# Interleaving the first two node chunks of each ODE step across the PE, ScalarE and VectorE schedules

A Trainium2 kernel in raw Bass, reviewed for correctness before it was run.

## The reference

~~~python
import numpy as np
import jax
import jax.numpy as jnp
def _softmax(x, axis=-1):
    return jax.nn.softmax(x, axis=axis)
def _gelu(x):
    return jax.nn.gelu(x, approximate=True)
def _silu(x):
    return jax.nn.silu(x)
def _sigmoid(x):
    return jax.nn.sigmoid(x)
def _layernorm(x, axis=-1, eps=1e-05):
    m = jnp.mean(x, axis=axis, keepdims=True)
    v = jnp.var(x, axis=axis, keepdims=True)
    return (x - m) / jnp.sqrt(v + eps)
def _scatter_add(tgt, idx, src, axis=0):
    return tgt.at[idx].add(src)
def _segment_sum(src, seg, n):
    return jax.ops.segment_sum(src, seg, n)
kernel_name = 'mk_gnn_preln_d2_gnn_r32_c5fe02'
def setup_inputs(seed: int=0):
    np.random.seed(seed)
    _w = jnp.asarray
    def _rec_inputs():
        import jax
        import jax.numpy as jnp
        _gk = jax.random.key(seed)
        x = -0.0003713 + 1 * jax.random.normal(jax.random.fold_in(_gk, 1), (3125, 128), jnp.float32)
        src = jax.random.randint(jax.random.fold_in(_gk, 2), (50000,), 0, 3125, jnp.int32)
        dst = jnp.minimum((3125 * jax.random.uniform(jax.random.fold_in(_gk, 3), (50000,)) ** 2.0).astype(jnp.int32), 99999)
        _o = jnp.argsort(dst, stable=True)
        src = src[_o]
        dst = dst[_o]
        return (x, src, dst)
    x, src, dst = _rec_inputs()
    def _L0_gnn_setup():
        import jax, jax.numpy as jnp
        import numpy as np
        N_NODES = 3125
        N_EDGES = 20000
        IN_FEATS = 128
        OUT_FEATS = 128
        key = jax.random.key(seed)
        k1, k2, k3, k4, k5 = jax.random.split(key, 5)
        feature = jax.random.normal(k1, (N_NODES, IN_FEATS), dtype=jnp.float32)
        src = jax.random.randint(k2, (N_EDGES,), 0, N_NODES, dtype=jnp.int64)
        dst = jax.random.randint(k3, (N_EDGES,), 0, N_NODES, dtype=jnp.int64)
        bound = 1.0 / np.sqrt(IN_FEATS)
        W = jax.random.uniform(k4, (OUT_FEATS, IN_FEATS), minval=-bound, maxval=bound, dtype=jnp.float32)
        b = jax.random.uniform(k5, (OUT_FEATS,), minval=-bound, maxval=bound, dtype=jnp.float32)
        return {'feature': feature, 'src': src, 'dst': dst, 'W': W, 'b': b}
    _L0_gnn_all = _L0_gnn_setup()
    _L0_gnn_in = {k: v for k, v in _L0_gnn_all.items() if k in ('W', 'b')}
    del _L0_gnn_all
    def _L1_gnn_setup():
        import jax, jax.numpy as jnp
        import numpy as np
        N_NODES = 50000
        N_EDGES = 25000
        IN_DIM = 128
        HID = 128
        TIME = 6.0
        STEPS = 12
        key = jax.random.key(seed)
        ks = jax.random.split(key, 8)
        gat_out = jax.random.normal(ks[0], (N_NODES, IN_DIM), dtype=jnp.float32)
        edge_index = jax.random.randint(ks[1], (2, N_EDGES), 0, N_NODES, dtype=jnp.int64)
        W_in = jax.random.normal(ks[2], (IN_DIM, HID), dtype=jnp.float32) * (1.0 / np.sqrt(IN_DIM))
        b_in = jnp.zeros((HID,), dtype=jnp.float32)
        W1 = jax.random.normal(ks[3], (HID, 2 * HID), dtype=jnp.float32) * (1.0 / np.sqrt(HID))
        b1 = jnp.zeros((2 * HID,), dtype=jnp.float32)
        W2 = jax.random.normal(ks[4], (2 * HID, HID), dtype=jnp.float32) * (1.0 / np.sqrt(2 * HID))
        b2 = jnp.zeros((HID,), dtype=jnp.float32)
        clearance = jnp.full((1,), 0.1, dtype=jnp.float32)
        return {'gat_out': gat_out, 'edge_index': edge_index, 'W_in': W_in, 'b_in': b_in, 'W1': W1, 'b1': b1, 'W2': W2, 'b2': b2, 'clearance': clearance}
    _L1_gnn_all = _L1_gnn_setup()
    _L1_gnn_in = {k: v for k, v in _L1_gnn_all.items() if k in ('W_in', 'b_in', 'W1', 'b1', 'W2', 'b2', 'clearance')}
    del _L1_gnn_all
    return {'x': x, 'src': src, 'dst': dst, 'L0_gnn_W': _L0_gnn_in['W'], 'L0_gnn_b': _L0_gnn_in['b'], 'L1_gnn_W_in': _L1_gnn_in['W_in'], 'L1_gnn_b_in': _L1_gnn_in['b_in'], 'L1_gnn_W1': _L1_gnn_in['W1'], 'L1_gnn_b1': _L1_gnn_in['b1'], 'L1_gnn_W2': _L1_gnn_in['W2'], 'L1_gnn_b2': _L1_gnn_in['b2'], 'L1_gnn_clearance': _L1_gnn_in['clearance']}
def reference(x, src, dst, L0_gnn_W, L0_gnn_b, L1_gnn_W_in, L1_gnn_b_in, L1_gnn_W1, L1_gnn_b1, L1_gnn_W2, L1_gnn_b2, L1_gnn_clearance):
    import jax
    import jax.numpy as jnp
    def _L0_gnn_ref(feature, src, dst, W, b):
        import jax, jax.numpy as jnp
        import numpy as np
        N_NODES = 3125
        N_EDGES = 20000
        IN_FEATS = 128
        OUT_FEATS = 128
        msgs = feature[src]
        h = jax.ops.segment_sum(msgs, dst, num_segments=N_NODES)
        return h @ W.T + b
    def _L1_gnn_ref(gat_out, edge_index, W_in, b_in, W1, b1, W2, b2, clearance):
        import jax, jax.numpy as jnp
        import numpy as np
        N_NODES = 50000
        N_EDGES = 25000
        IN_DIM = 128
        HID = 128
        TIME = 6.0
        STEPS = 12
        N = gat_out.shape[0]
        dt = TIME / STEPS
        src, dst = (edge_index[0], edge_index[1])
        h = jnp.tanh(gat_out @ W_in + b_in)
        deg = jax.ops.segment_sum(jnp.ones((src.shape[0],), dtype=h.dtype), dst, num_segments=N)
        deg = jnp.clip(deg, 1.0, None)[:, None]
        decay = jax.nn.relu(clearance)
        def step(h, _):
            agg = jax.ops.segment_sum(h[src], dst, num_segments=N) / deg
            diff = jnp.tanh(jax.nn.gelu(agg @ W1 + b1, approximate=False) @ W2 + b2)
            h = h + (diff - decay * h) * dt
            return (h, None)
        h, _ = jax.lax.scan(step, h, None, length=STEPS)
        return h
    edge_index = jnp.stack([src, dst])
    h = jnp.maximum(_layernorm(x, axis=-1), 0.0)
    x = x + _L0_gnn_ref(h, src, dst, L0_gnn_W, L0_gnn_b)
    h = jnp.maximum(_layernorm(x, axis=-1), 0.0)
    x = x + _L1_gnn_ref(h, edge_index, L1_gnn_W_in, L1_gnn_b_in, L1_gnn_W1, L1_gnn_b1, L1_gnn_W2, L1_gnn_b2, L1_gnn_clearance)
    return x
_drawn_inputs = setup_inputs
def setup_inputs(seed=0):
    import zlib
    import numpy as np
    out = dict(_drawn_inputs(seed))
    spreads = {'L1_gnn_b_in': (0.0, 0.1), 'L1_gnn_b1': (0.0, 0.1), 'L1_gnn_b2': (0.0, 0.1)}
    factors = {'L0_gnn_b': 6.317}
    for name, (base, spread) in spreads.items():
        noise = np.random.default_rng([zlib.crc32(name.encode()), seed]).standard_normal(out[name].shape)
        drawn = base * np.exp(spread * noise) if base else spread * noise
        out[name] = jnp.asarray(drawn.astype(out[name].dtype))
    for name, factor in factors.items():
        out[name] = (out[name] * factor).astype(out[name].dtype)
    return out
~~~

## The kernel before

This version passed the check below.

Parts that the change does not touch are left out, as marked.

~~~python
from contextlib import ExitStack
import concourse.bass as bass
from concourse import mybir
ALU = mybir.AluOpType
ACT = mybir.ActivationFunctionType
AX = mybir.AxisListType
F32 = mybir.dt.float32
F16 = mybir.dt.float16
I32 = mybir.dt.int32
P = 128
STEPS = 12
DT = 6.0 / STEPS
EPS = 1e-5
LN_SCALE = 2.0 ** 11
J = 7
CH = 512
GROUPS = 26
STEPS_1 = 8
STEPS_2 = GROUPS // 2
CLASSES = 32
TILES = (4, 3, 4, 3, 4, 3, 4)
ds = bass.ds
# ... lines 23 to 32 left out
def graph_layers_kernel(nc, x, src, dst, W0, b0, W_in, b_in, W1, b1, W2, b2, clearance, out):
    N, D = x.shape
    E = src.shape[0]
    HID = W1.shape[1]
    KT = sum(TILES)
    EC = 2 * STEPS_1 * GROUPS
    WJ = 448
    NP = J * WJ
    WC = NP // CLASSES
    NCH = len(TILES)
    PW = KT * 2 * D
    K0 = [sum(TILES[:c]) for c in range(NCH)]
    assert E <= P * EC and D == P and WC <= P and CLASSES * WC == NP and N <= NP and HID == 2 * D and NP <= KT * P and KT * P - NP < P
    rdeg_dram = nc.dram_tensor("rdeg_scratch", [NP], F32, kind="Internal").ap()
    w_max_dram = nc.dram_tensor("w_max_scratch", [P * 3], F32, kind="Internal").ap()
    x_dram = nc.dram_tensor("x_scratch", [P, KT * D], F32, kind="Internal").ap()
    x1_dram = nc.dram_tensor("x1_scratch", [P, KT * D], F32, kind="Internal").ap()
# ... lines 50 to 57 left out
    PIECES = [list(pieces(c)) for c in range(NCH)]
    def piece_rows(dram, piece):
        row, n, _, _ = piece
        return dram[ds(row, n, CLASSES), :]
    def piece_tile(tiles, piece):
        _, n, p, tile = piece
        return tiles[p:p + n, tile, :]
    with ExitStack() as ctx:
        def sb(name, shape, dt=F32):
            return ctx.enter_context(nc.sbuf_tensor(name, shape, dt))
        def sem(name):
            return ctx.enter_context(nc.semaphore(name))
# ... lines 70 to 93 left out
        psum = ctx.enter_context(nc.psum_tensor("psum", [P, 8, CH], F32))
# ... lines 95 to 157 left out
        def over_places(v, n):
            u = v.shape[1] // 2
            return v.rearrange("p (u o t) -> p u o t", o=1, t=2).broadcast_to([P, u, n, 2])
        def edge_rows(dram, tile):
            full = E // EC
            yield dram[0:full * EC].rearrange("(p c) -> p c", c=EC), tile[0:full, :]
# ... lines 164 to 181 left out
        N_XLOADS = sum(len(p) for p in PIECES)
        N_WLOADS = 9
        N_EDGES = 4
        PAD_SRC = -CLASSES * P * (KT + 1)
# ... lines 186 to 193 left out
        FLAGB = 4
        DEG = ps[J][:, 0:WJ]
        BANK_CLASSES = (5, 5, 5, 5, 4, 4, 4)
# ... lines 197 to 201 left out
        with nc.Block() as block:
            @block.sync
            def _(sp):
                sp.wait_ge(s_fill, 2)
                for dram, tile in ((src, src_i), (dst, dst_i)):
                    for part, rows_of_part in edge_rows(dram, tile):
                        sp.dma_start(rows_of_part, part).then_inc(s_edges, 16)
                sp.dma_start(w0_f32, W0).then_inc(s_w, 16)
# ... lines 210 to 315 left out
            def _(dve):
# ... lines 317 to 320 left out
                RE = 1.5 * 2.0 ** 23
                link(nc.vector.tensor_scalar(s_class, src_i, CLASSES - 1, None, ALU.bitwise_and))
                link(nc.vector.scalar_tensor_tensor(s_pos, s_class, float(CLASSES * WC - 1), src_i, ALU.mult, ALU.add))
                link(nc.vector.tensor_scalar(s_tile, s_pos, 1.0 / (CLASSES * P), -(P - 1) / (2.0 * P), ALU.mult, ALU.add))
# ... lines 325 to 330 left out
                link(nc.vector.scalar_tensor_tensor(s_low, k16, -float(CLASSES * P), s_pos, ALU.mult, ALU.add))
                link(nc.vector.tensor_scalar(d_class, dst_i, CLASSES - 1, None, ALU.bitwise_and))
                link(nc.vector.scalar_tensor_tensor(d_mid, d_class, -1.0, dst_i, ALU.mult, ALU.add))
                link(nc.vector.tensor_scalar(d_key, d_class, float(P), float(-CLASSES * P // 2), ALU.mult, ALU.add))
# ... lines 335 to 343 left out
                def own_counts(oh, steps, n, v, s_basec, s_v, s_prod):
                    dve.wait_ge(s_basec, 4)
                    def here(i):
                        return oh[:, i * n:(i + 1) * n]
                    def own(i):
                        wait(dve, s_v, min(i + 1, steps - 1))
# ... lines 350 to 380 left out
                link(nc.vector.tensor_scalar(stat[:, 0, 0:1], decay[:, 1:2], DT, 1.0, ALU.mult, ALU.add))
                link(nc.vector.tensor_scalar(stat[:, 0, 1:2], stat[:, 0, 0:1], -1.0, None, ALU.mult))
                link(nc.vector.tensor_tensor(stat[:, 0, 0:1], stat[:, 0, 0:1], stat[:, 0, 1:2], ALU.max))
                link(nc.vector.memset(bound[:, 0:1], 1.0))
                for t in range(STEPS):
                    link(nc.vector.tensor_scalar(bound[:, t + 1:t + 2], bound[:, t:t + 1], stat[:, 0, 0:1], DT,
                                                 ALU.mult, ALU.add))
                link(nc.vector.tensor_scalar(unscale[:, :].bitcast(I32), bound[:, :].bitcast(I32), 0x7F800000, None,
                                             ALU.bitwise_and))
                link(nc.vector.tensor_scalar(unscale[:, :], unscale[:, :], 2.0 ** -14, None, ALU.mult))
                link(nc.vector.reciprocal(scale[:, :], unscale[:, :]))
                newton = Chain(dve, s_cn)
# ... lines 393 to 395 left out
                newton(nc.vector.tensor_tensor(ln_tmp, ln_root, ln_tmp, ALU.add))
                newton(nc.vector.tensor_scalar(ln_tmp, ln_tmp, 0.5 / LN_SCALE, None, ALU.mult))
                newton(nc.vector.reciprocal(ln_inv, ln_tmp))
                nc.vector.tensor_tensor(ln_shift, ln_neg_mean, ln_inv, ALU.mult).then_inc(s_inv0, 1)
# ... lines 400 to 432 left out
                dve.wait_ge(s_flag, 3)
                nc.vector.tensor_scalar(flag_f16, flag, P - 0.5, None, ALU.is_gt).then_inc(s_flag, 1)
                dve.wait_ge(s_wmall, 16)
                small(nc.vector.tensor_reduce(w_max[:, 0:3], w_max_all.rearrange("p (q c) -> p c q", c=3), AX.X, ALU.max))
                small(nc.vector.tensor_reduce(w_max[:, 3:4], bound[:, :], AX.X, ALU.max))
                small(nc.vector.tensor_scalar(w_max[:, 4:5], w_max[:, 3:4], w_max[:, 0:1], float(D), ALU.mult, ALU.mult))
                small(nc.vector.tensor_tensor(w_max[:, 1:2], w_max[:, 1:2], w_max[:, 4:5], ALU.add))
                small(nc.vector.tensor_scalar(w_max[:, 0:3], w_max[:, 0:3], 2.0 ** -40, None, ALU.max))
                small(nc.vector.tensor_scalar(mlp_unscale[:, :].bitcast(I32), w_max[:, 0:3].bitcast(I32), 0x7F800000,
                                              None, ALU.bitwise_and))
                small(nc.vector.tensor_scalar(mlp_unscale[:, :], mlp_unscale[:, :], 2.0 ** -14, None, ALU.mult))
                small(nc.vector.reciprocal(mlp_scale[:, :], mlp_unscale[:, :]))
                small(nc.vector.tensor_scalar(gelu_scale[:, :], unscale[:, 0:STEPS], mlp_unscale[:, 0:1], None, ALU.mult))
                small(nc.vector.tensor_tensor(out_unscale[:, :], mlp_unscale[:, 1:2], mlp_unscale[:, 2:3], ALU.mult))
                for w, half, c in ((w1_f32, [v[:, :] for v in w1_half], 0), (w2_f32, [v[:, :, :] for v in w2_half], 2)):
                    small(nc.vector.tensor_scalar(half[0], w, mlp_scale[:, c:c + 1], None, ALU.mult))
                    small(nc.vector.scalar_tensor_tensor(half[1], w, mlp_scale[:, c:c + 1], half[0],
                                                         ALU.mult, ALU.subtract))
# ... lines 451 to 464 left out
            def _(pe):
# ... lines 466 to 468 left out
                def counts(oh, steps, n, banks, cut, s_oh, s_base):
                    for chain in range(2):
                        for half in range(2):
                            lo, hi = cut[half] * 2 * n, cut[half + 1] * 2 * n
                            out_bank = ps[banks[chain][half]][:, 0:hi - lo]
                            for i in range(steps):
                                if chain == 0 and half == 0:
                                    pe.wait_ge(s_oh, i + 1)
                                for ch in range(2):
                                    at = (2 * i + ch) * cut[2] * 2 * n
                                    last = nc.tensor.matmul(out_bank, tri, oh[:, at + lo:at + hi],
                                                            start=(i == 0 and ch == 0),
                                                            stop=(chain == 0 and i == steps - 1 and ch == 1))
                            if chain == 1:
                                for i in range(steps):
# ... lines 484 to 487 left out
                def ranks(oh, table, g, u, n, s_prod, s_rank):
# ... lines 489 to 494 left out
                    last.then_inc(s_rank, 1)
                def clear(table, n, before):
                    for g, (b, lo, hi) in enumerate(table):
                        before(b)
                        nc.tensor.matmul(ps[b][:, 0:(hi - lo) * n], eye, zeros[:, 0:(hi - lo) * n], start=True, stop=True)
                def place_rows(i, chain, item, u, at, ring, val, n, columns, table, s_used):
# ... lines 501 to 525 left out
                for g in range(len(RANK2)):
                    ranks(class_oh, RANK2, g, U2, CLASSES, q_prod, q_rank)
                clear(TAB2, 2 * CLASSES, lambda b: pe.wait_ge(q_basec, b) if b else None)
                pe.wait_ge(q_val, 4)
                for i in range(STEPS_2):
# ... lines 531 to 538 left out
                def degrees(k, j):
                    nc.tensor.matmul(DEG, sum_in_row[j], adj_block(k, j), start=False, stop=(k == KT - 1 and j == J - 1))
                pe.wait_ge(q_rankc, len(RANK2))
                nc.tensor.matmul(DEG, eye, zeros[:, 0:WJ], start=True, stop=False)
# ... lines 543 to 568 left out
        def overflowed(eng):
            return eng.If(eng.value_load(overflow[0:1, 0:1], min_val=0, max_val=1 << 30) > 0)
        with nc.Block() as block:
            @block.sync
            def _(sp):
                with overflowed(sp):
                    sp.wait_ge(g_fill, 2)
                    for dram, tile in ((src, src_g), (dst, dst_g)):
                        for part, rows_of_part in edge_rows(dram, tile):
                            sp.dma_start(rows_of_part, part).then_inc(g_edges, 16)
            @block.gpsimd
# ... lines 580 to 591 left out
            def _(dve):
                with overflowed(dve):
# ... lines 594 to 596 left out
                    for whole, pos in ((src_g, src_f), (dst_g, dst_f)):
                        link(nc.vector.tensor_scalar(class_g, whole, CLASSES - 1, None, ALU.bitwise_and))
                        link(nc.vector.scalar_tensor_tensor(pos, class_g, float(CLASSES * WC - 1), whole,
                                                            ALU.mult, ALU.add))
                        link(nc.vector.tensor_scalar(pos, pos, 1.0 / CLASSES, None, ALU.mult))
                    link(nc.vector.tensor_scalar(dst_f, dst_f, float(-(NP // 2)), None, ALU.add))
                    dve.sem_inc(s_evac, 1)
                    with dve.Fori(0, KT) as k:
                        with dve.Fori(0, EC) as c:
                            n = k * EC + c
                            dve.wait_ge(s_ohused, n + 1)
                            nc.vector.tensor_scalar(onehot_dst[:, ds((n % 2) * NP, NP)], iota_dst,
                                                    dst_f[:, ds(c, 1)], None, ALU.is_equal)
                            nc.vector.tensor_scalar(onehot_src[:, ds((n % 2) * P, P)], iota_g, src_f[:, ds(c, 1)],
                                                    None, ALU.is_equal).then_inc(s_oh, 1)
                        dve.wait_ge(s_oh, (k + 1) * EC)
                        nc.vector.tensor_scalar(src_f, src_f, float(-P), None, ALU.add).then_inc(s_rel, 1)
                        dve.wait_ge(s_rel, k + 1)
                        dve.wait_ge(s_ohused, 2 + (k + 1) * EC)
# ... lines 616 to 619 left out
            def _(pe):
                with overflowed(pe):
                    pe.sem_inc(s_ohused, 2)
                    def products(k, c, start, stop):
# ... lines 624 to 628 left out
                        last.then_inc(s_ohused, 1)
                        return last
                    with pe.Fori(0, KT) as k:
                        pe.wait_ge(s_evac, k + 1)
# ... lines 633 to 644 left out
        LAST = STEPS - 1
# ... lines 646 to 653 left out
        def cols(c):
            return slice(K0[c] * P, min((K0[c] + TILES[c]) * P, NP))
        def width(c):
            return min(TILES[c] * P, NP - K0[c] * P)
        def nodes(c):
            return TILES[c] * D
        def tiles_of(region, c):
            return region[:, K0[c] * D:(K0[c] + TILES[c]) * D]
        def half_tiles(t, c, h):
            v = parts[:, (t % 2) * PW + K0[c] * 2 * D:(t % 2) * PW + (K0[c] + TILES[c]) * 2 * D]
            return v.rearrange("p (a h d) -> p a h d", a=TILES[c], h=2)[:, :, h, :]
        def by_tile(v, c):
            return v.rearrange("p (a d) -> p a d", a=TILES[c])
        def row_over(row, c):
            return row.rearrange("p (o d) -> p o d", o=1).broadcast_to([P, TILES[c], D])
        HALVES = ((0, 0), (1, 0), (0, 1))
        s_degmax, s_rdeg, s_rdegout, s_rdegall = sem("s_degmax"), sem("s_rdeg"), sem("s_rdegout"), sem("s_rdegall")
        u_agg, u_sum, u_y, u_xin, u_add, u_x1, u_x1out, u_mean = (
            sem("u_agg"), sem("u_sum"), sem("u_y"), sem("u_xin"), sem("u_add"), sem("u_x1"), sem("u_x1out"), sem("u_mean"))
        u_sq, u_var, u_root, u_cf, u_inv, u_ln, u_lnt, u_lntc, u_in, u_pre, u_st, u_hi, u_lo = (
            sem("u_sq"), sem("u_var"), sem("u_root"), sem("u_cf"), sem("u_inv"), sem("u_ln"), sem("u_lnt"),
            sem("u_lntc"), sem("u_in"), sem("u_pre"), sem("u_st"), sem("u_hi"), sem("u_lo"))
        (t_agg, t_aggs, t_ahi, t_alo, t_hid, t_gelu, t_hhi, t_hlo, t_out, t_pre, t_tanh, t_cs, t_state, t_shi,
         t_parts, t_x1, t_fin, t_store) = (
            sem("t_agg"), sem("t_aggs"), sem("t_ahi"), sem("t_alo"), sem("t_hid"), sem("t_gelu"), sem("t_hhi"),
            sem("t_hlo"), sem("t_out"), sem("t_pre"), sem("t_tanh"), sem("t_cs"), sem("t_state"), sem("t_shi"),
            sem("t_parts"), sem("t_x1"), sem("t_fin"), sem("t_store"))
        Y, LNT, INB = ps[6], ps[7], ps[5]
        HIDB, OUTB = (ps[2], ps[3]), ps[4]
        def bank_of(n):
            return ps[n % 2]
        with nc.Block() as block:
            @block.sync
            def _(sp):
                for c in range(NCH):
                    wait(sp, u_add, c)
                    sp.dma_start(x_buf[:, 0:nodes(c)], tiles_of(x_dram, c)).then_inc(u_xin, 16)
                    if c == 0:
                        sp.wait_ge(s_rdeg, 1)
                        sp.dma_start(rdeg_dram.rearrange("(j m) -> j m", j=J), rdeg_rows).then_inc(s_rdegout, 16)
                        sp.wait_ge(s_rdegout, 16)
                        sp.dma_start(rdeg[:, :], rdeg_dram.rearrange("(a n) -> a n", a=1).broadcast_to([P, NP]))\
                            .then_inc(s_rdegall, 16)
                    sp.wait_ge(u_x1, c + 1)
                    sp.dma_start(tiles_of(x1_dram, c), x1_buf[:, 0:nodes(c)]).then_inc(u_x1out, 16)
                sp.wait_ge(u_x1out, 16 * NCH)
                sp.wait_ge(t_agg, LAST * NCH)
                sp.dma_start(x1_all, x1_dram[:, :]).then_inc(t_x1, 16)
                n = 0
                for c in range(NCH):
                    sp.wait_ge(t_fin, c + 1)
                    for piece in PIECES[c]:
                        sp.dma_start(piece_rows(out, piece), piece_tile(x1_all.rearrange("p (k d) -> p k d", k=KT), piece))\
                            .then_inc(t_store, 16)
                        n += 1
                sp.wait_ge(t_store, 16 * n)
            @block.tensor
            def _(pe):
                def aggregate(n, t, c, before=None, after=None):
                    for k in range(KT):
                        if before is not None:
                            before(k)
                        for h in range(2):
                            at = (t % 2) * PW + (2 * k + h) * D
                            last = nc.tensor.matmul(bank_of(n)[:, 0:width(c)], parts[:, at:at + D],
                                                    adj[:, k * NP + cols(c).start:k * NP + cols(c).stop],
                                                    start=(k == 0 and h == 0), stop=(k == KT - 1 and h == 1))
                        if after is not None:
                            after(k)
                    return last
                def product(c):
                    pe.wait_ge(u_sum, c + 1)
                    wait(pe, u_x1, c)
                    for i in range(TILES[c]):
                        last = nc.tensor.matmul(Y[:, i * D:(i + 1) * D], agg[:, i * P:(i + 1) * P], w0t,
                                                start=True, stop=True)
                    last.then_inc(u_y, 1)
                def normed_to_features(c):
                    pe.wait_ge(u_ln, c + 1)
                    wait(pe, u_lntc, c)
                    for i in range(TILES[c]):
                        last = nc.tensor.transpose(LNT[:, i * P:(i + 1) * P], normed[:, i * D:(i + 1) * D], ident[:, :])
                    last.then_inc(u_lnt, 1)
                def input_product(c):
                    pe.wait_ge(u_lntc, c + 1)
                    wait(pe, u_pre, c)
                    for i in range(TILES[c]):
                        last = nc.tensor.matmul(INB[:, i * D:(i + 1) * D], lnt_buf[:, i * P:(i + 1) * P], w_in,
                                                start=True, stop=True)
                    last.then_inc(u_in, 1)
                for c in range(NCH):
                    def after(k, c=c):
                        if c >= 1 and k == 2:
                            product(c - 1)
                        if c >= 2 and k == 4:
                            normed_to_features(c - 2)
                        if c >= 2 and k == 10:
                            input_product(c - 2)
                    wait(pe, u_sum, c - 1)
                    aggregate(c, 1, c, after=after).then_inc(u_agg, 1)
                def project_up(n, c):
                    pe.wait_ge(t_alo, n + 1)
                    wait(pe, t_gelu, 2 * n)
                    for half in range(2):
                        for i, (hw, ha) in enumerate(HALVES):
                            last = nc.tensor.matmul(HIDB[half][:, 0:width(c)], w1_half[hw][:, half * P:(half + 1) * P],
                                                    agg_half[ha][:, 0:width(c)], start=(i == 0), stop=(i == 2))
                        last.then_inc(t_hid, 1)
                def project_down(n, c):
                    wait(pe, t_pre, n)
                    pe.wait_ge(t_hlo, 2 * n + 2)
                    for a in range(TILES[c]):
                        for half in range(2):
                            for i, (hw, ha) in enumerate(HALVES):
                                last = nc.tensor.matmul(OUTB[:, a * D:(a + 1) * D], hid_half[half][ha][:, a * P:(a + 1) * P],
                                                        w2_half[hw][:, half, :], start=(half == 0 and i == 0),
                                                        stop=(half == 1 and i == 2))
                    last.then_inc(t_out, 1)
                UP = 5
                def down_at(c):
                    return 13 if c == 0 else 16 if c == NCH - 1 else 19
                for t in range(STEPS):
                    for c in range(NCH):
                        n = t * NCH + c
                        def before(k, t=t, c=c):
                            if c == 0 and k in K0:
                                if t == 0:
                                    pe.wait_ge(u_lo, K0.index(k) + 1)
                                else:
                                    pe.wait_ge(t_parts, (t - 1) * NCH + K0.index(k) + 1)
                        def after(k, n=n, c=c):
                            if n == 0:
                                if k == 2:
                                    product(NCH - 1)
                                if k == 4:
                                    normed_to_features(NCH - 2)
                                if k == 10:
                                    input_product(NCH - 2)
                                if k == K0[NCH - 1] - 1:
                                    normed_to_features(NCH - 1)
                                    input_product(NCH - 1)
                            else:
                                if k == UP:
                                    project_up(n - 1, (c - 1) % NCH)
                                if k == down_at(c):
                                    project_down(n - 1, (c - 1) % NCH)
                        if n < 2:
                            pe.wait_ge(u_sum, NCH - 1 + n)
                        else:
                            pe.wait_ge(t_aggs, n - 1)
                        aggregate(NCH + n, t, c, before, after).then_inc(t_agg, 1)
                project_up(STEPS * NCH - 1, NCH - 1)
                project_down(STEPS * NCH - 1, NCH - 1)
            @block.scalar
            def _(act):
                def features(c):
                    act.wait_ge(u_lnt, c + 1)
                    wait(act, u_in, c)
                    nc.scalar.activation(lnt_buf[:, 0:nodes(c)], LNT[:, 0:nodes(c)], ACT.Copy).then_inc(u_lntc, 1)
                def variance(c):
                    act.wait_ge(u_mean, c + 1)
                    for i in range(TILES[c]):
                        ins = nc.scalar.activation(squares[:, i * D:(i + 1) * D], x1_buf[:, i * D:(i + 1) * D], ACT.Square,
                                                   bias=stat[:, 1, i:i + 1], accum_out=stat[:, 2, i:i + 1])
                    ins.then_inc(u_sq, 1)
                    act.wait_ge(u_sq, c + 1)
                    nc.scalar.activation(stat[:, 3, 0:TILES[c]], stat[:, 2, 0:TILES[c]], ACT.Copy, scale=1.0 / D,
                                         bias=EPS).then_inc(u_var, 1)
                    act.wait_ge(u_var, c + 1)
                    nc.scalar.activation(stat[:, 4, 0:TILES[c]], stat[:, 3, 0:TILES[c]], ACT.Sqrt).then_inc(u_root, 1)
                def normalize(c):
                    act.wait_ge(u_inv, c + 1)
                    wait(act, u_lnt, c)
                    for i in range(TILES[c]):
                        ins = nc.scalar.activation(normed[:, i * D:(i + 1) * D], x1_buf[:, i * D:(i + 1) * D], ACT.Relu,
                                                   scale=stat[:, 5, i:i + 1], bias=stat[:, 6, i:i + 1])
                    ins.then_inc(u_ln, 1)
                def first_state(c):
                    act.wait_ge(u_pre, c + 1)
                    nc.scalar.activation(tiles_of(state, c), pre_buf[:, 0:nodes(c)], ACT.Tanh).then_inc(u_st, 1)
                for c in range(NCH):
                    if c >= 1:
                        features(c - 1)
                    variance(c)
                    if c >= 1:
                        first_state(c - 1)
                    normalize(c)
                features(NCH - 1)
                first_state(NCH - 1)
                def gelu(t, c):
                    n = t * NCH + c
                    for half in range(2):
                        act.wait_ge(t_hid, 2 * n + 1 + half)
                        wait(act, t_hlo, 2 * n - 1 + half)
                        nc.scalar.activation(hid[half][:, 0:width(c)], HIDB[half][:, 0:width(c)], ACT.Gelu,
                                             bias=b1_col[:, half:half + 1], scale=gelu_scale[:, t:t + 1]).then_inc(t_gelu, 1)
                def tanh(t, c):
                    act.wait_ge(t_pre, t * NCH + c + 1)
                    nc.scalar.activation(diff[:, 0:nodes(c)], diff[:, 0:nodes(c)], ACT.Tanh).then_inc(t_tanh, 1)
                for t in range(STEPS):
                    gelu(t, 0)
                    for c in range(1, NCH - 1):
                        tanh(t, c - 1)
                        gelu(t, c)
                    tanh(t, NCH - 2)
                    gelu(t, NCH - 1)
                    tanh(t, NCH - 1)
            @block.vector
            def _(dve):
                def residual(c):
                    n = nodes(c)
                    dve.wait_ge(u_agg, c + 1)
                    wait(dve, u_y, c)
                    nc.vector.tensor_scalar(agg[:, 0:width(c)], bank_of(c)[:, 0:width(c)], 1.0 / LN_SCALE, None, ALU.mult)\
                        .then_inc(u_sum, 1)
                    dve.wait_ge(u_y, c + 1)
                    dve.wait_ge(u_xin, 16 * (c + 1))
                    wait(dve, u_x1out, 16 * c)
                    wait(dve, u_ln, c)
                    nc.vector.tensor_tensor(x1_buf[:, 0:n], Y[:, 0:n], x_buf[:, 0:n], ALU.add).then_inc(u_add, 1)
                    dve.wait_ge(u_add, c + 1)
                    nc.vector.tensor_tensor(by_tile(x1_buf[:, 0:n], c), by_tile(x1_buf[:, 0:n], c), row_over(b0_row, c),
                                            ALU.add).then_inc(u_x1, 1)
                    dve.wait_ge(u_x1, c + 1)
                    link(nc.vector.tensor_reduce(stat[:, 0, 0:TILES[c]], by_tile(x1_buf[:, 0:n], c), AX.X, ALU.add))
                    nc.vector.tensor_scalar(stat[:, 1, 0:TILES[c]], stat[:, 0, 0:TILES[c]], -1.0 / D, None, ALU.mult)\
                        .then_inc(u_mean, 1)
                def add_bias(c):
                    dve.wait_ge(u_in, c + 1)
                    wait(dve, u_st, c)
                    nc.vector.tensor_tensor(by_tile(pre_buf[:, 0:nodes(c)], c), by_tile(INB[:, 0:nodes(c)], c),
                                            row_over(b_in_row, c), ALU.add).then_inc(u_pre, 1)
                def inverse_root(c):
# ... lines 887 to 890 left out
                    link(nc.vector.tensor_tensor(tmp, root, tmp, ALU.add))
                    link(nc.vector.tensor_scalar(tmp, tmp, 0.5, None, ALU.mult))
                    link(nc.vector.reciprocal(inv, tmp))
                    nc.vector.tensor_tensor(shift, neg_mean, inv, ALU.mult).then_inc(u_inv, 1)
                def first_halves(c):
                    dve.wait_ge(u_st, c + 1)
                    s = by_tile(tiles_of(state, c), c)
                    nc.vector.tensor_scalar(half_tiles(0, c, 0), s, scale[:, 0:1], None, ALU.mult).then_inc(u_hi, 1)
                    dve.wait_ge(u_hi, c + 1)
                    nc.vector.scalar_tensor_tensor(half_tiles(0, c, 1), s, scale[:, 0:1], half_tiles(0, c, 0),
                                                   ALU.mult, ALU.subtract).then_inc(u_lo, 1)
                link = Chain(dve, u_cf)
                nc.vector.tensor_scalar(rdeg_rows, DEG[0:J, :], 1.0, None, ALU.max).then_inc(s_degmax, 1)
                dve.wait_ge(s_degmax, 1)
                nc.vector.reciprocal(rdeg_rows, rdeg_rows).then_inc(s_rdeg, 1)
# ... lines 906 to 913 left out
                first_halves(NCH - 1)
                def mean(t, c):
                    n = t * NCH + c
                    w = width(c)
                    dve.wait_ge(t_agg, n + 1)
                    nc.vector.tensor_tensor(agg[:, 0:w], bank_of(NCH + n)[:, 0:w], rdeg[:, cols(c)], ALU.mult)\
                        .then_inc(t_aggs, 1)
                    dve.wait_ge(t_aggs, n + 1)
                    wait(dve, t_hid, 2 * n)
                    nc.vector.tensor_copy(agg_half[0][:, 0:w], agg[:, 0:w]).then_inc(t_ahi, 1)
                    dve.wait_ge(t_ahi, n + 1)
                    nc.vector.tensor_tensor(agg_half[1][:, 0:w], agg[:, 0:w], agg_half[0][:, 0:w], ALU.subtract)\
                        .then_inc(t_alo, 1)
                def split_hidden(t, c):
                    n = t * NCH + c
                    w = width(c)
                    wait(dve, t_out, n)
                    for half in range(2):
                        hi, lo = hid_half[half]
                        dve.wait_ge(t_gelu, 2 * n + 1 + half)
                        nc.vector.tensor_scalar(hi[:, 0:w], hid[half][:, 0:w], mlp_scale[:, 1:2], None, ALU.mult)\
                            .then_inc(t_hhi, 1)
                        dve.wait_ge(t_hhi, 2 * n + 1 + half)
                        nc.vector.scalar_tensor_tensor(lo[:, 0:w], hid[half][:, 0:w], mlp_scale[:, 1:2], hi[:, 0:w],
                                                       ALU.mult, ALU.subtract).then_inc(t_hlo, 1)
                def before_tanh(t, c):
                    dve.wait_ge(t_out, t * NCH + c + 1)
                    nc.vector.scalar_tensor_tensor(by_tile(diff[:, 0:nodes(c)], c), by_tile(OUTB[:, 0:nodes(c)], c),
                                                   out_unscale[:, :], row_over(b2_row, c), ALU.mult, ALU.add).then_inc(t_pre, 1)
                def update(t, c):
                    n = t * NCH + c
                    s, d = tiles_of(state, c), diff[:, 0:nodes(c)]
                    dve.wait_ge(t_tanh, n + 1)
                    nc.vector.scalar_tensor_tensor(d, s, decay[:, 1:2], d, ALU.mult, ALU.add).then_inc(t_cs, 1)
                    dve.wait_ge(t_cs, n + 1)
                    nc.vector.scalar_tensor_tensor(s, d, DT, s, ALU.mult, ALU.add).then_inc(t_state, 1)
                    dve.wait_ge(t_state, n + 1)
                    if t == LAST:
                        dve.wait_ge(t_x1, 16)
                        nc.vector.tensor_tensor(tiles_of(x1_all, c), tiles_of(x1_all, c), s, ALU.add).then_inc(t_fin, 1)
                        return
                    hi, lo = half_tiles(t + 1, c, 0), half_tiles(t + 1, c, 1)
                    nc.vector.tensor_scalar(hi, by_tile(s, c), scale[:, t + 1:t + 2], None, ALU.mult).then_inc(t_shi, 1)
                    dve.wait_ge(t_shi, n + 1)
                    nc.vector.scalar_tensor_tensor(lo, by_tile(s, c), scale[:, t + 1:t + 2], hi, ALU.mult, ALU.subtract)\
                        .then_inc(t_parts, 1)
                dve.wait_ge(s_rdegall, 16)
                dve.wait_ge(u_x1out, 16 * NCH)
                for t in range(STEPS):
                    mean(t, 0)
                    split_hidden(t, 0)
                    for c in range(1, NCH - 1):
                        mean(t, c)
                        before_tanh(t, c - 1)
                        update(t, c - 1)
                        split_hidden(t, c)
                    before_tanh(t, NCH - 2)
                    update(t, NCH - 2)
                    mean(t, NCH - 1)
                    split_hidden(t, NCH - 1)
                    before_tanh(t, NCH - 1)
                    update(t, NCH - 1)
_INS = ['x', 'src', 'dst', 'L0_gnn_W', 'L0_gnn_b', 'L1_gnn_W_in', 'L1_gnn_b_in', 'L1_gnn_W1', 'L1_gnn_b1', 'L1_gnn_W2',
        'L1_gnn_b2', 'L1_gnn_clearance']
def kernel(**inputs):
    import numpy as _np
    import concourse.bacc as _bacc
    from concourse import mybir as _mybir
    from concourse.bass_utils import run_bass_kernel_spmd as _run
    nc = _bacc.Bacc("TRN2", target_bir_lowering=False, num_devices=1, dynamic_dma_scratch_size=512)
    arrays, args = {}, []
    for name in _INS:
        a = _np.ascontiguousarray(inputs[name])
        arrays[f"in_{name}"] = a
        args.append(nc.dram_tensor(f"in_{name}", a.shape, _mybir.dt.from_np(a.dtype), kind="ExternalInput").ap())
    shape = inputs['x'].shape
    args.append(nc.dram_tensor("out_0", shape, _mybir.dt.float32, kind="ExternalOutput").ap())
    graph_layers_kernel(nc, *args)
    r = _run(nc, [arrays], core_ids=[0])
    return r.results[0]["out_0"]
~~~

## The change

At a step boundary the TensorE has to wait for the last chunk's new state before it can finish aggregating chunk 0. The change runs source tiles 0–20 of both chunk 0 and chunk 1 first, in their two separate PSUM banks. It then waits once for the last chunk's state halves and finishes both chunks with tiles 21–24. The MLP projections of chunks 0–5 move to explicit hook points in chunks 2–6, and the ScalarE and VectorE orders are rearranged so that chunks 0 and 1 are taken as a pair.

~~~diff
--- before.py
+++ after.py
@@ -708,10 +708,10 @@
                         n += 1
                 sp.wait_ge(t_store, 16 * n)
             @block.tensor
             def _(pe):
-                def aggregate(n, t, c, before=None, after=None):
-                    for k in range(KT):
+                def aggregate(n, t, c, before=None, after=None, tiles=range(KT)):
+                    for k in tiles:
                         if before is not None:
                             before(k)
                         for h in range(2):
                             at = (t % 2) * PW + (2 * k + h) * D
@@ -768,41 +768,61 @@
                                 last = nc.tensor.matmul(OUTB[:, a * D:(a + 1) * D], hid_half[half][ha][:, a * P:(a + 1) * P],
                                                         w2_half[hw][:, half, :], start=(half == 0 and i == 0),
                                                         stop=(half == 1 and i == 2))
                     last.then_inc(t_out, 1)
-                UP = 5
-                def down_at(c):
-                    return 13 if c == 0 else 16 if c == NCH - 1 else 19
+                EARLY, LATE = range(K0[NCH - 1]), range(K0[NCH - 1], KT)
+                def state_halves(t, c):
+                    if t == 0:
+                        pe.wait_ge(u_lo, c + 1)
+                    else:
+                        pe.wait_ge(t_parts, (t - 1) * NCH + c + 1)
+                HOOKS = {2: ((4, project_up, 0), (10, project_up, 1), (14, project_down, 0), (23, project_down, 1)),
+                         3: ((8, project_up, 2), (20, project_down, 2)),
+                         4: ((5, project_up, 3), (19, project_down, 3)),
+                         5: ((5, project_up, 4), (19, project_down, 4)),
+                         6: ((5, project_up, 5), (16, project_down, 5))}
                 for t in range(STEPS):
-                    for c in range(NCH):
-                        n = t * NCH + c
-                        def before(k, t=t, c=c):
-                            if c == 0 and k in K0:
-                                if t == 0:
-                                    pe.wait_ge(u_lo, K0.index(k) + 1)
-                                else:
-                                    pe.wait_ge(t_parts, (t - 1) * NCH + K0.index(k) + 1)
-                        def after(k, n=n, c=c):
-                            if n == 0:
-                                if k == 2:
-                                    product(NCH - 1)
-                                if k == 4:
-                                    normed_to_features(NCH - 2)
-                                if k == 10:
-                                    input_product(NCH - 2)
-                                if k == K0[NCH - 1] - 1:
-                                    normed_to_features(NCH - 1)
-                                    input_product(NCH - 1)
-                            else:
-                                if k == UP:
-                                    project_up(n - 1, (c - 1) % NCH)
-                                if k == down_at(c):
-                                    project_down(n - 1, (c - 1) % NCH)
+                    n0 = t * NCH
+                    def first(k, t=t):
+                        if k in K0:
+                            state_halves(t, K0.index(k))
+                    def beside_first(k, t=t, n0=n0):
+                        if t == 0:
+                            if k == 2:
+                                product(NCH - 1)
+                            if k == 4:
+                                normed_to_features(NCH - 2)
+                            if k == 10:
+                                input_product(NCH - 2)
+                        else:
+                            if k == 5:
+                                project_up(n0 - 1, NCH - 1)
+                            if k == 14:
+                                project_down(n0 - 1, NCH - 1)
+                    def beside_second(k, t=t):
+                        if t == 0:
+                            if k == 4:
+                                normed_to_features(NCH - 1)
+                            if k == 11:
+                                input_product(NCH - 1)
+                    for c, beside in ((0, beside_first), (1, beside_second)):
+                        n = n0 + c
                         if n < 2:
                             pe.wait_ge(u_sum, NCH - 1 + n)
                         else:
                             pe.wait_ge(t_aggs, n - 1)
-                        aggregate(NCH + n, t, c, before, after).then_inc(t_agg, 1)
+                        aggregate(NCH + n, t, c, first if c == 0 else None, beside, EARLY)
+                    state_halves(t, NCH - 1)
+                    for c in range(2):
+                        aggregate(NCH + n0 + c, t, c, tiles=LATE).then_inc(t_agg, 1)
+                    for c in range(2, NCH):
+                        n = n0 + c
+                        def after(k, n0=n0, c=c):
+                            for tile, part_of, chunk in HOOKS[c]:
+                                if k == tile:
+                                    part_of(n0 + chunk, chunk)
+                        pe.wait_ge(t_aggs, n - 1)
+                        aggregate(NCH + n, t, c, None, after).then_inc(t_agg, 1)
                 project_up(STEPS * NCH - 1, NCH - 1)
                 project_down(STEPS * NCH - 1, NCH - 1)
             @block.scalar
             def _(act):
@@ -851,9 +871,11 @@
                     act.wait_ge(t_pre, t * NCH + c + 1)
                     nc.scalar.activation(diff[:, 0:nodes(c)], diff[:, 0:nodes(c)], ACT.Tanh).then_inc(t_tanh, 1)
                 for t in range(STEPS):
                     gelu(t, 0)
-                    for c in range(1, NCH - 1):
+                    gelu(t, 1)
+                    tanh(t, 0)
+                    for c in range(2, NCH - 1):
                         tanh(t, c - 1)
                         gelu(t, c)
                     tanh(t, NCH - 2)
                     gelu(t, NCH - 1)
@@ -960,10 +982,14 @@
                 dve.wait_ge(s_rdegall, 16)
                 dve.wait_ge(u_x1out, 16 * NCH)
                 for t in range(STEPS):
                     mean(t, 0)
+                    mean(t, 1)
                     split_hidden(t, 0)
-                    for c in range(1, NCH - 1):
+                    split_hidden(t, 1)
+                    before_tanh(t, 0)
+                    update(t, 0)
+                    for c in range(2, NCH - 1):
                         mean(t, c)
                         before_tanh(t, c - 1)
                         update(t, c - 1)
                         split_hidden(t, c)
~~~

## The check

The check is the build for the chip, then a run in the instruction-level simulator with its race detector on. The run must end, and the outputs must be finite and agree with the reference within bounds. The ways it can end:

A. it passes
B. a data race: two accesses to the same memory (SBUF, PSUM or DRAM) that nothing orders, a PSUM bank conflict among them
C. a semaphore race: a wait that different increments can meet, or an increment or clear that is not ordered with a wait and can change what the wait sees
D. deadlock or hang: instructions wait on each other for ever, whether the build finds the cycle, the simulator stops, or the run times out
E. NaN or inf turns up in an output or on the way
F. wrong values: finite, but they differ from the reference by more than the check allows
G. a read of memory that was never written or still holds another tile's data, or an access out of bounds
H. the build refuses the kernel: no space, an operand or instruction that the hardware rules do not allow, or a check of the builder such as low-precision accumulation
I. the chip stops the program with an error

## The review, before the run

**Constants.** `K0 = [0,4,7,11,14,18,21]`, so `EARLY` is tiles 0–20 and `LATE` is tiles 21–24. Below, n0 = 7t.

**PSUM accumulation: safe.** Chunks 0 and 1 use `ps[(7+n0)%2]` and the other bank, so the two open groups never share a bank. `start` fires only at k=0 in the EARLY pass and `stop` only at k=24 in the LATE pass. Work between them goes to banks 2–7.

**Bank reuse: safe.**
- Chunk 0 waits for `t_aggs >= n0-1` and chunk 1 for `t_aggs >= n0`.
- Chunk 2 waits for `n0+1`, which is mean(0)'s evacuation. Chunk 3 waits for `n0+2`.
- At t=0 the waits are `u_sum` 6 and 7, covering banks 1 and 0.

**`t_agg` counts: safe.** There are two LATE increments, in chunk order, plus five full chunks, so seven per step. `sp.wait_ge(t_agg, LAST * NCH)` still means that steps 0–10 are over.

**`parts`: safe.** `first` waits for chunks 0–5 at their K0 tiles, and `state_halves(t, NCH - 1)` precedes LATE. `update` writes the other half of the buffer after `t_agg` proves that the previous step's PE reads ended.

**t=0 prologue: safe.** `product(6)`, `normed_to_features(5)` and `input_product(5)` still precede the `u_lo >= 6` wait at k=18. The chunk 6 pair runs in chunk 1's EARLY pass, before the `u_lo >= 7` wait.

**Deadlock: none found.**
- mean(1) waits for `t_hid >= 2n0+2`. That comes from project_up(n0) at chunk 2, k=4, which needs only mean(0).
- project_up(n0+1) at k=10 needs mean(1) and gelu(0).
- project_down(n0) at k=14 needs split_hidden(0).
- project_down(n0+1) at k=23 needs split_hidden(1) and before_tanh(0). VectorE reaches both before mean(2) waits for chunk 2.
- ScalarE runs gelu(0), gelu(1), tanh(0), tanh(1), gelu(2), which agrees with this order.
- Chunks 3–6 keep up, before_tanh and down in the same cyclic relation.

**`agg_half`, `hid`, `hid_half`, `diff`, `OUTB`, `HIDB`: safe.** The waits on `t_hid`, `t_hlo`, `t_out`, `t_pre`, `t_gelu`, `t_tanh` and `t_state` still cover every reuse from chunk to chunk, including chunks 0 and 1 back to back.

**`agg`: the least trusted place.** This is one buffer that every `mean` rewrites. The last reader in mean(0) is `nc.vector.tensor_tensor(agg_half[1][:, 0:w], agg[:, 0:w], agg_half[0][:, 0:w], ALU.subtract)`, which increments `t_alo` to n0+1.

- Before the change, `split_hidden(t, c)` stood between that read and the next `mean`. It waits for `t_gelu`, which follows `t_hid`, which follows project_up's `t_alo` wait. The read was therefore known to be complete by a chain of semaphores.
- Now `mean(t, 1)` follows `mean(t, 0)` directly. Its first instruction overwrites `agg[:, 0:384]` after only `dve.wait_ge(t_agg, n + 1)`, that is `t_agg >= n0+2`.
- That increment comes from chunk 1's LATE matmuls, which wait for nothing mean(0) does to `agg`.
- `wait(dve, t_hid, 2 * n)` in mean(1) would close the chain, but it stands after the write of `agg`.
- So a write after a read in columns 0–383 has only VectorE issue order behind it, in all 12 steps.

The rest of the kernel does not rely on issue order for this. The fallback path waits for `dve.wait_ge(s_oh, (k + 1) * EC)` before it rewrites `src_f`, which is the same hazard on the same engine. No unordered same-engine reuse is visible in the earlier passing code, so it offers no proof that the detector tolerates one. A `wait(dve, t_alo, n)` ahead of the write would order it.

The remaining doubt is whether the race detector accepts in-order VectorE reads as enough. Values would probably be right, because the next VectorE operation normally starts after the pipe drains.

**Numerics, shapes and uninitialised reads: unchanged.** Each chunk's matmul order over k is the same, widths are 512, 384 and 448 as before, and nothing new is read.

Chances: A 0.31, B 0.60, C 0.02, D 0.03, E 0.005, F 0.015, G 0.01, H 0.005, I 0.005.

Forecast: B.

## The result

The version failed with a data race.

~~~text
RaceCondition: Single-core race (core 0)
WRITE(agg) without proper synchronization with prior op READ(agg) which is DVE instruction #302, but this WRITE is only synchronized with DVE instructions through #301.
Prior Instruction I-12771 : DVE TensorTensor wait:S[t_ahi]>=1 out=[dt.float16@work_set+512:[[6144, 128], [1, 512]]] in=[dt.float32@agg_set:[[512, 128], [1, 512]], dt.float16@work_set:[[6144, 128], [1, 512]]] op=AluOpType.subtract  update:S[t_alo]++1
Current Instruction I-12773 : DVE TensorTensor wait:S[t_agg]>=2 out=[dt.float32@agg_set:[[512, 128], [1, 384]]] in=[dt.float32@psum_set:[[4096, 128], [1, 384]], dt.float32@rdeg_set+512:[[3136, 128], [1, 384]]] op=AluOpType.mult  update:S[t_aggs]++1
~~~

## The repair

A later version passed the same check. Against the failing version:

~~~diff
--- before.py
+++ after.py
@@ -932,18 +932,19 @@
                     inverse_root(c)
                     if c >= 1:
                         first_halves(c - 1)
                 add_bias(NCH - 1)
                 first_halves(NCH - 1)
                 def mean(t, c):
                     n = t * NCH + c
                     w = width(c)
                     dve.wait_ge(t_agg, n + 1)
+                    wait(dve, t_alo, n)
                     nc.vector.tensor_tensor(agg[:, 0:w], bank_of(NCH + n)[:, 0:w], rdeg[:, cols(c)], ALU.mult)\
                         .then_inc(t_aggs, 1)
                     dve.wait_ge(t_aggs, n + 1)
                     wait(dve, t_hid, 2 * n)
                     nc.vector.tensor_copy(agg_half[0][:, 0:w], agg[:, 0:w]).then_inc(t_ahi, 1)
                     dve.wait_ge(t_ahi, n + 1)
                     nc.vector.tensor_tensor(agg_half[1][:, 0:w], agg[:, 0:w], agg_half[0][:, 0:w], ALU.subtract)\
                         .then_inc(t_alo, 1)
                 def split_hidden(t, c):
~~~

## Why

**The fault.** `agg` is a single buffer that every `mean` rewrites. In `mean(t, 0)` its last reader is the subtract `nc.vector.tensor_tensor(agg_half[1][:, 0:w], agg[:, 0:w], agg_half[0][:, 0:w], ALU.subtract)`, which raises `t_alo`. The change put `mean(t, 1)` straight after it. That call first writes `agg` after `dve.wait_ge(t_agg, n + 1)` alone.

**Matching the message.** The prior instruction waits for `S[t_ahi]>=1`, is 512 columns wide, subtracts and raises `t_alo`. In `mean`, `t_ahi >= n + 1` gives n = 0, and chunk 0 has width 4 × 128 = 512. So it is the subtract of t = 0, chunk 0.

The current instruction waits for `S[t_agg]>=2`, hence n = 1. Its width of 384 is 3 × 128, which is chunk 1. It multiplies PSUM by `rdeg` into `agg`. The two accesses overlap in columns 0 to 383.

**Why nothing orders them.** The subtract had waited on `t_ahi`, which the copy into `agg_half[0]` raised. VectorE therefore knew that the copy was complete, which fits "only synchronized with DVE instructions through #301". Completion of #302 is known only through `t_alo`.

The overwriting instruction's wait, `t_agg >= 2`, is met by chunk 1's LATE matmuls. At t = 0 their order rests on `u_sum`, `u_lo` and the prologue hooks. None of these depends on `t_alo` reaching 1. The first PE wait for that value is `pe.wait_ge(t_alo, n + 1)` in `project_up(n0)`, which now runs inside chunk 2. `mean(t, 1)` does wait on `t_hid`, which follows from that projection, but only after `agg` has been overwritten.

**Why the earlier order passed.** `split_hidden(t, c)` used to stand between one `mean` and the next. It waits for `t_gelu`, which follows `t_hid`, which follows PE's `t_alo` wait. The read was thus covered by a chain of semaphores, with no wait on `t_alo` itself in `mean`.

**The extent.** By the code, only the pair chunk 0, chunk 1 is exposed, once in each of 12 steps. Every other `mean` except the very first, which has no `mean` before it, still follows a `split_hidden` of the chunk before it. The run reported only the first occurrence.

**The repair.** One line, `wait(dve, t_alo, n)`, stands before the write. For chunk 1 of step t it asks for `t_alo >= 7t + 1`, which the subtract of chunk 0 raises when it completes. This is a cure, since the write now cannot start before the read has finished. It cannot deadlock, because all n increments come from earlier instructions of the same queue. For the other chunks the value has already been reached through `split_hidden`, or is 0 for the very first `mean`.

The diff changes nothing else. The EARLY/LATE split, the hooks and the ScalarE order are as in the failing version, and they passed the check with this one wait added.

**Not settled.** The body of the helper `wait` is left out above; its use with n = 0 suggests that it skips or trivially meets such a wait. Whether the failing version would have given right values was not run.

## On a chip

Harm is possible but not shown. The Trainium skill's page "VectorE: DVE Perf Modes" says that the pipeline drain is no data-visibility fence and reports stale same-engine reads after a write, while this fault is a write after a read, which it does not report as measured. Both instructions sweep columns upward from 0, so by the code the write probably stays behind the read, but no run above shows it.

## The review in hindsight

The review was right. The deciding step was to ask what proves the last read of `agg` complete, and to find that an old proof ran through `split_hidden`, which the new order moved behind `mean(t, 1)`. It then saw that "`wait(dve, t_hid, 2 * n)` in mean(1) would close the chain, but it stands after the write of `agg`", and named the wait that the repair adds.

One reason was weak. It said that values would probably be right "because the next VectorE operation normally starts after the pipe drains". The skill page it could rest on says that the drain is not a visibility fence and that an instruction that is not held starts earlier. The order in which the columns are swept would have been the better ground. This did not affect the forecast.

The 0.31 left for a pass rested on doubt whether the detector accepts issue order on one engine. The kernel's own wait on `s_oh` before `src_f` is rewritten, and its chained waits between dependent VectorE instructions, pointed to the answer.

## What to carry to other kernels

When calls on one engine are reordered, list each single buffer they share and ask which semaphore proves the last read complete before the next write. A proof that ran through a call now moved later is lost, even though both accesses sit in the same in-order queue. A wait that would close the chain helps only if it stands before the overwriting instruction. The race detector used here does not count issue order on VectorE as synchronisation.
